# A change to a kernel

A Trainium2 kernel in Tile. Each change is traced through the code before it is run; then its result is given, and at the end why.

## The kernel

This version passes the check below. Parts that the changes do not touch are left out, as marked.

~~~python
# ... lines 1 to 5 stand in the diff
from concourse.masks import make_identity
from concourse._compat import with_exitstack
F32 = mybir.dt.float32
F16 = mybir.dt.float16
FP8 = mybir.dt.float8e4
I32 = mybir.dt.int32
AF = mybir.ActivationFunctionType
OP = mybir.AluOpType
AX = mybir.AxisListType
LN_EPS = 1e-5
L1_SLOPE = 0.01
L3_ALPHA = 0.2
L3_NEG = -1.0e12
C_OFF = 320
C_DIAG = 480
S_SCALE = 256.0
SUM_MAX = 1.0e30
LN_MAX = 11.5
LANES = ("m", "a", "c")
N_SCRATCH = {"m": 5, "a": 4, "c": 5}
N_ROW = {"m": 2, "a": 2, "c": 1}
N_HID = 6
MORE_OFF = 4
MORE_DIAG = 0
MAIN_US = 243.0
FIRST_US = 118.0
# ... lines 32 to 34 left out
def tile_four_gnn_layers(
    ctx: ExitStack,
    tc: tile.TileContext,
    x: bass.AP,
    adj: bass.AP,
    w0: bass.AP,
    b0: bass.AP,
    w1: bass.AP,
    b1: bass.AP,
    we1: bass.AP,
    be1: bass.AP,
    we2: bass.AP,
    be2: bass.AP,
    wu1: bass.AP,
    bu1: bass.AP,
    wu2: bass.AP,
    bu2: bass.AP,
    gamma: bass.AP,
    beta: bass.AP,
    w3: bass.AP,
    a3: bass.AP,
    out: bass.AP,
):
    nc = tc.nc
    B, N, D = x.shape
    P = 128
    T = N // P
    HALF = 512
    NH = N // HALF
    L = we1.shape[0]
    KB = wu1.shape[2] // P
    G = 32
    J = P // G
    Q = T // NH
    CK_OFF = (C_OFF + P - 1) // P
    CK_DIAG = (C_DIAG + P - 1) // P
    TAIL = C_OFF % P
    assert 2 * TAIL == P
    assert D == P and N % HALF == 0
# ... lines 74 to 144 stand in the diff
            for v in (we1_sb[:, l], be1_sb[:, l : l + 1]):
                nc.vector.tensor_scalar(v, v, unit[:, i, l : l + 1], None, op0=OP.mult)
    def flat(t):
        return t.rearrange("p t d -> p (t d)")
    def over_t(v, n=T):
# ... lines 150 to 161 stand in the diff
            tag, bufs = self.banks[self.turn_of % len(self.banks)]
            self.turn_of += 1
            return self.psum.tile([P, HALF], F32, tag=tag, name=name, bufs=bufs)
        def halves(self, name):
            for h in range(NH):
                ps = self.one(f"{name}_{h}").rearrange("p (t d) -> p t d", d=P)
                yield range(h * Q, (h + 1) * Q), ps
        def spread(self, src, name):
            n = src.shape[1]
            bn = self.small([P, T, 6], "bn", f"bn_{name}")[:, :n]
            for t in range(n):
                nc.vector.bn_stats(bn[:, t], src[:, t])
            st = self.small([P, 4, T], "stat", f"st_{name}")[:, :, :n]
            nc.vector.tensor_add(st[:, 0], bn[:, :, 1], bn[:, :, 4])
            nc.vector.tensor_sub(st[:, 1], bn[:, :, 1], bn[:, :, 4])
            nc.vector.tensor_add(st[:, 2], bn[:, :, 2], bn[:, :, 5])
            nc.vector.scalar_tensor_tensor(
                st[:, 1], st[:, 1], D / 4.0, st[:, 1], op0=OP.mult, op1=OP.mult
            )
            nc.vector.tensor_add(st[:, 1], st[:, 1], st[:, 2])
            nc.vector.tensor_scalar(st[:, 1], st[:, 1], 1.0 / D, LN_EPS, op0=OP.mult, op1=OP.add)
# ... lines 183 to 185 left out
        def normal(self, src, dst, func, name):
            rstd, mean, less = self.spread(src, name)
            nc.vector.scalar_tensor_tensor(less, mean, -1.0, rstd, op0=OP.mult, op1=OP.mult)
            for t in range(T):
                nc.scalar.activation(
                    dst[:, t], src[:, t], func, scale=rstd[:, t : t + 1], bias=less[:, t : t + 1]
                )
        def transposed(self, src, name, dst=None):
            dst = self.scratch(f"hT_{name}") if dst is None else dst
            for ts, ps in self.halves(f"tp_{name}"):
                for i, t in enumerate(ts):
                    nc.tensor.transpose(ps[:, i], src[:, t], ident)
# ... lines 198 to 203 left out
        def by_node(self, hT, w, name):
            for ts, ps in self.halves(f"bn_{name}"):
                for i, t in enumerate(ts):
                    nc.tensor.matmul(ps[:, i], hT[:, t], w, start=True, stop=True)
                yield slice(ts[0], ts[-1] + 1), ps
# ... lines 209 to 213 left out
        def neighbours(self, mat, z, name):
            ps = self.one(f"nb_{name}")[:, :D]
# ... lines 216 to 218 left out
        def both(self, hT, w, name):
            for t in range(0, hT.shape[1], 2):
                ps = self.one(f"bb_{name}_{t}").rearrange("p (t v d) -> p t v d", v=2, d=D)
# ... lines 222 to 226 left out
                yield slice(t, t + 2), ps
        def layer0_own(self, xt, name):
            hT = self.pre_ln(xt, f"0_{name}")
            z = self.scratch(f"z0_{name}")
            own = self.scratch(f"own_{name}")
            for sl, ps in self.both(hT, wT[:, 0:2], f"0_{name}"):
                nc.scalar.activation(z[:, sl], ps[:, :, 1], AF.Copy)
                nc.vector.tensor_add(own[:, sl], ps[:, :, 0], over_t(b0_bc, 2))
            return z, own
        def layer0_tile(self, t, mat, z, own, rdeg, name):
            ps = self.neighbours(mat, z, f"0_{name}_{t}")
            nc.vector.scalar_tensor_tensor(
                own[:, t], ps, rdeg[:, t : t + 1], own[:, t], op0=OP.mult, op1=OP.add
            )
        def layer0_end(self, xt, own):
            nc.vector.scalar_tensor_tensor(xt, own, 0.0, xt, op0=OP.max, op1=OP.add)
        def layer1(self, xt, strip, rdeg, name):
            hT = self.pre_ln(xt, f"1_{name}")
            yield 6
            z = self.scratch(f"z1_{name}")
            for sl, ps in self.by_node(hT, wT[:, 2], f"z1_{name}"):
                nc.scalar.activation(z[:, sl], ps, AF.Copy)
            o = self.scratch(f"o1_{name}")
            for t in range(T):
                ps = self.neighbours(strip(t), z, f"1_{name}_{t}")
                nc.vector.scalar_tensor_tensor(
                    o[:, t], ps, rdeg[:, t : t + 1], b1_bc, op0=OP.mult, op1=OP.add
                )
                yield 2
            nc.vector.scalar_tensor_tensor(o, o, L1_SLOPE, o, op0=OP.mult, op1=OP.max)
            nc.vector.tensor_add(xt, xt, o)
        def update(self, l, xf, xfT, msgT, dst, name):
            h2 = flat(self.scratch(f"h2s_{name}")).rearrange("p (k n) -> p k n", k=KB)
            for kb in range(KB):
                ps = self.one(f"h2_{name}_{kb}")
                for i, src in enumerate((xfT, msgT)):
                    nc.tensor.matmul(
                        ps, wu1_sb[:, l, i, kb * P : (kb + 1) * P], src,
# ... lines 265 to 267 left out
                yield 2
# ... lines 269 to 275 left out
            yield 2
            ps = self.one(f"tx_{name}").rearrange("p (t d) -> p t d", d=P)
            for t in range(Q):
                nc.tensor.transpose(ps[:, t], new[:, t], ident)
            nc.vector.tensor_add(dst, ps, xf)
            yield 1
            rstd, mean, _ = self.spread(dst, f"y_{name}")
            for t in range(Q):
                nc.vector.tensor_scalar(
                    dst[:, t], dst[:, t], mean[:, t : t + 1], rstd[:, t : t + 1],
                    op0=OP.subtract, op1=OP.mult,
                )
            yield 2
            nc.vector.tensor_mul(dst, dst, over_t(rows["gamma"][:, l], Q))
            nc.vector.tensor_add(dst, dst, over_t(rows["beta"][:, l], Q))
            yield 1
        def weights(self, e, at, total, name):
# ... lines 293 to 295 left out
            nmax = self.small([P, 1], "nmax", f"nmax_{name}")
            nc.vector.tensor_reduce(nmax, e, axis=AX.X, op=OP.max, negate=True)
            nc.scalar.activation(e, e, AF.Exp, bias=nmax, accum_out=total)
        def sums_seen(self, rsum, name):
            pass
        def layer3(self, xt, row, name):
            hT = self.pre_ln(xt, f"3_{name}")
            yield 6
            wh = self.scratch(f"wh_{name}")
            for sl, ps in self.by_node(hT, w3_sb, f"wh_{name}"):
                nc.scalar.activation(wh[:, sl], ps, AF.Copy)
            whT = self.scratch(f"whT_{name}")
            self.by_feature(hT, w3_sb, whT, f"whT_{name}")
            ps = self.one(f"wh1_ps_{name}")
            for t in range(T):
                nc.tensor.matmul(ps[:, t : t + 1], whT[:, t], a3_sb[:, 0:1], start=True, stop=True)
            wh1 = self.small([P, T], "wh1", f"wh1_{name}")
            nc.vector.tensor_copy(wh1, ps[:, :T])
            wh2 = self.scratch(f"wh2_{name}")
            self.by_feature(whT, a2_bc, wh2, f"wh2_{name}")
            wh2 = flat(wh2)
            yield 8
            o = self.scratch(f"o3_{name}")
            rsum = self.small([P, 2, T], "rsum", f"rsum_{name}")
            for t in range(T):
                at = row(t)
                own = at[:, t * P : (t + 1) * P]
                nc.vector.tensor_add(own, own, ident)
# ... lines 324 to 327 left out
                self.weights(e, at, rsum[:, 0, t : t + 1], f"{name}_{t}")
                attT = self.scratch(f"attT_{name}_{t}")
                for ks, ps in self.halves(f"attT_ps_{name}_{t}"):
                    for i, k in enumerate(ks):
                        nc.tensor.transpose(ps[:, i], e[:, k * P : (k + 1) * P], ident)
# ... lines 333 to 336 left out
                yield 5
# ... lines 338 to 340 left out
            nc.scalar.activation(neg, neg, AF.Exp)
            nc.vector.scalar_tensor_tensor(o, o, 0.0, neg, op0=OP.max, op1=OP.add)
            nc.vector.scalar_tensor_tensor(xt, o, -1.0, xt, op0=OP.add, op1=OP.add)
    OFF = [(t, s) for t in range(T) for s in range(t + 1, T)]
    BUCKETS = OFF + [(s, s) for s in range(T)]
    INDEX = {ts: i for i, ts in enumerate(BUCKETS)}
    RUNS = (
        ((3, 0, 3), (1, 0, 1)), ((2, 0, 2), (7, 4, 6)),
        ((4, 0, 4),), ((5, 0, 4),), ((6, 0, 4),), ((7, 0, 4),),
        ((6, 4, 6), (7, 6, 7), (5, 4, 5)),
    )
    GROUPS = [tuple((t, s) for s, lo, hi in g for t in range(lo, hi)) for g in RUNS]
    DIAG = [tuple((s, s) for s in range(h * Q, (h + 1) * Q)) for h in range(NH)]
    GROUPS = [DIAG[0], *GROUPS, DIAG[1]]
    SECOND = min(k for k, g in enumerate(GROUPS) if any(max(tu) >= Q for tu in g))
    FIRST = max(k for k, g in enumerate(GROUPS) if any(min(tu) < Q for tu in g))
    assert sorted(sum(GROUPS, ())) == sorted(BUCKETS)
# ... lines 358 to 364 stand in the diff
            nc.vector.scalar_tensor_tensor(e, e, L3_ALPHA, e, op0=OP.mult, op1=OP.max)
            nc.scalar.activation(e, e, AF.Exp)
            nc.vector.scalar_tensor_tensor(
                e, at, 0.0, e, op0=OP.is_gt, op1=OP.mult, accum_out=total
            )
        def sums_seen(self, rsum, name):
            seen = self.small([P, T], "seen", f"seen_{name}")
            nc.vector.tensor_tensor(seen, rsum[:, 0], rsum[:, 1], op=OP.max)
            nc.vector.tensor_scalar(seen, seen, SUM_MAX, None, op0=OP.is_le)
            one = self.small([P, 1], "seen1", f"seen1_{name}")
            nc.vector.tensor_reduce(one, seen, axis=AX.X, op=OP.min)
            nc.vector.tensor_tensor(self.fine, self.fine, one, op=OP.min)
    class Edges:
        def __init__(self, stack):
            self.work = stack.enter_context(tc.tile_pool(name="work", bufs=2))
            self.con = stack.enter_context(tc.tile_pool(name="con", bufs=1))
            self.hot = stack.enter_context(tc.tile_pool(name="hot", bufs=1))
            self.dram = stack.enter_context(
                tc.tile_pool(name="dram", bufs=2, space=bass.MemoryType.DRAM)
            )
            self.psum = stack.enter_context(
                tc.tile_pool(name="psum", bufs=1, space=bass.MemoryType.PSUM)
            )
            own = {"m": ("pre", 2), "a": ("a", 1), "c": ("c", 1)}
            self.m, self.a, self.c = (
                Lane(self.work, v, N_SCRATCH[v], self.psum, [own[v]]) for v in LANES
            )
# ... lines 392 to 398 stand in the diff
        def acc(self, h, name):
            ps = self.psum.tile([P, HALF], F32, tag=f"acc{h}", name=name)
            nc.tensor.matmul(ps, self.zero16, self.iota2, start=True, stop=True)
            return ps
        def constants(self):
            con = self.con
            self.eye16 = con.tile([P, P], F16, name="eye16")
            nc.vector.tensor_copy(self.eye16, ident)
            self.zero16 = con.tile([P, P], F16, name="zero16")
            nc.vector.memset(self.zero16, 0.0)
            self.ones16 = con.tile([P, 1], F16, name="ones16")
            nc.vector.memset(self.ones16, 1.0)
            self.iota2 = con.tile([P, HALF], F16, name="iota2")
            self.tri2 = con.tile([P, P], F16, name="tri2")
            self.low2 = con.tile([P, P], F16, name="low2")
            odd = con.tile([P, CK_DIAG], F32, name="odd")
            i0 = self.a.scratch("i0").bitcast(I32)[:, :Q]
            nc.gpsimd.iota(i0, pattern=[[2, HALF]], base=0, channel_multiplier=0)
            nc.vector.tensor_copy(self.iota2, i0)
            i1 = self.a.scratch("i1").bitcast(I32)[:, 0]
            nc.gpsimd.iota(i1, pattern=[[1, P]], base=0, channel_multiplier=-1)
            nc.vector.tensor_scalar(self.low2, i1, 0.0, 2.0, op0=OP.is_gt, op1=OP.mult)
            nc.vector.tensor_add(self.tri2, self.low2, ident)
            i2 = self.a.scratch("i2").bitcast(I32)[:, 0, :CK_DIAG]
            nc.gpsimd.iota(i2, pattern=[[2 * P, CK_DIAG]], base=1, channel_multiplier=2)
            nc.vector.tensor_copy(odd, i2)
            iota_off = con.tile([P, CK_OFF * P], F16, name="iota_off")
            nc.vector.tensor_copy(iota_off[:, :C_OFF], self.iota2[:, :C_OFF])
            nc.vector.tensor_copy(iota_off[:, C_OFF:], self.iota2[:, C_OFF - TAIL : C_OFF])
            odd_off = con.tile([P, CK_OFF], F32, name="odd_off")
            nc.vector.tensor_copy(odd_off, odd[:, :CK_OFF])
            last = odd_off[TAIL:, CK_OFF - 1 : CK_OFF]
# ... lines 431 to 436 stand in the diff
            self.be2 = con.tile([P, L], F32, name="be2_s")
# ... lines 438 to 455 stand in the diff
            for l in range(1, L):
                nc.vector.scalar_tensor_tensor(
                    lim[:, l : l + 1], top[:, l - 1, 0:1], LN_MAX, top[:, l - 1, 1:2],
                    op0=OP.mult, op1=OP.add,
                )
            mag = self.a.scratch("mag")[:, : 2 * L].rearrange("p (l h) d -> p l h d", h=2)
            nc.scalar.activation(mag, we1_sb, AF.Abs)
            ps = self.a.one("bound")
            for l in range(L):
                for h in range(2):
                    nc.tensor.matmul(
                        ps[:, 2 * l + h : 2 * l + h + 1], mag[:, l, h], lim[:, l : l + 1],
                        start=True, stop=True,
                    )
            bnd = work.tile([P, L], F32, tag="end", name="bnd")
            nc.vector.tensor_reduce(
                bnd, ps[:, : 2 * L].rearrange("p (l h) -> p l h", h=2), axis=AX.X, op=OP.add
            )
            nc.scalar.activation(lim, be1_sb, AF.Abs)
            nc.vector.tensor_add(bnd, bnd, lim)
            ps = self.a.one("bound_t")
            nc.tensor.transpose(ps[:L, :P], bnd, ident)
# ... lines 478 to 486 left out
            for i in range(2):
                nc.vector.tensor_scalar(
                    sel[:, i], ident[:L, :L], exp[:, 1 + i : 2 + i], None, op0=OP.mult
                )
            ones = work.tile([L, P], F32, tag="rank", name="ones")
            nc.vector.memset(ones, 1.0)
            ps = self.a.one("unit")
            nc.tensor.matmul(
                ps[:, : 2 * L], ones, sel.rearrange("k i l -> k (i l)"), start=True, stop=True
            )
            nc.vector.tensor_copy(unit.rearrange("p i l -> p (i l)"), ps[:, : 2 * L])
            scale_layer(0)
            self.be1 = self.con.tile([P, L, D], F32, name="be1_rows")
            for l in range(L):
                turn = self.a.scratch(f"turn_{l}")[:, 0]
                nc.vector.tensor_copy(turn, be1_sb[:, l : l + 1].to_broadcast([P, P]))
                ps = self.a.one(f"be1_{l}")
                nc.tensor.transpose(ps[:, :P], turn, ident)
                nc.vector.tensor_copy(self.be1[:, l], ps[:, :P])
        def load(self, lane, src, name):
            r = self.row(lane, name)
# ... lines 508 to 514 stand in the diff
            copy = self.dram.tile([P, T, P], F32, tag=tag, name=name)
            nc.sync.dma_start(copy, t)
            return copy
        def back(self, t, copy):
            nc.sync.dma_start(t, copy)
            return t
        def first(self, b):
            s = self.next = Batch()
            lane, name = self.a, f"{b}"
            xt = self.work.tile([P, T, D], F32, tag="x", name=f"x_{b}")
            nc.sync.dma_start(xt, x[b].rearrange("(t p) d -> p t d", p=P))
            z, own = lane.layer0_own(xt, name)
            yield 8
            s.adjT = self.dram.tile([N, N], F32, tag="adjT", name=f"adjT_{b}")
            has = self.work.tile([P, len(BUCKETS), P], FP8, tag="has", name=f"has_{b}", bufs=1)
            deg = self.work.tile([P, 2, T], F32, tag="deg", name=f"deg_{b}")
            rdeg = deg[:, 1]
            for t in range(T):
# ... lines 533 to 536 left out
                ct = self.load("a", self.columns(adj[b], t), f"ct_{b}_{t}")
                turned = lane.scratch(f"tn_{b}_{t}")
                nc.scalar.activation(turned, at, AF.Copy, accum_out=deg[:, 0, t : t + 1])
                nc.vector.reciprocal(rdeg[:, t : t + 1], deg[:, 0, t : t + 1])
                for ks, ps in lane.halves(f"tn_{b}_{t}"):
                    for i, k in enumerate(ks):
                        nc.tensor.transpose(ps[:, i], at[:, k], ident)
                    nc.scalar.activation(turned[:, ks[0] : ks[-1] + 1], ps, AF.Copy)
                nc.sync.dma_start(self.columns(s.adjT, t), turned)
                parts = [(INDEX[t, t], t, t + 1)]
                if t + 1 < T:
                    parts.append((INDEX[t, t + 1], t + 1, T))
# ... lines 549 to 553 left out
                yield 2
                lane.layer0_tile(t, ct, z, own, rdeg, name)
                yield 2
            lane.layer0_end(xt, own)
            self.count(s, has, name)
            yield 2
            yield from lane.layer1(
                xt, lambda t: self.load("a", self.columns(s.adjT, t), f"l1_{b}_{t}"), rdeg, name
            )
            s.xf = self.work.tile([P, T, D], F32, tag="xf0", name=f"xf0_{b}", bufs=1)
            s.xT = self.kept(lane.pre_ln(xt, f"2_{name}", dst=s.xf), "xT", f"xT0_{b}")
            s.x = self.kept(xt, "x", f"xk_{b}")
            yield 6
            yield from self.build(s, has, name)
        def count(self, s, has, name):
# ... lines 569 to 576 left out
            s.mid = self.work.tile([P, nb], F32, tag="mid", name=f"mid_{name}")
# ... lines 578 to 580 left out
            nc.vector.scalar_tensor_tensor(
                s.mid, po[:, :nb], -1.0, s.wid, op0=OP.mult, op1=OP.subtract
            )
            nc.vector.tensor_sub(end, s.cnt, s.mid)
            top = self.work.tile([P, 2], F32, tag="top", name=f"top_{name}")
            nc.vector.tensor_reduce(top[:, 0:1], end[:, :no], axis=AX.X, op=OP.max)
            nc.vector.tensor_reduce(top[:, 1:2], end[:, no:], axis=AX.X, op=OP.max)
            nc.vector.tensor_tensor(self.most, self.most, top, op=OP.max)
        def hot_tile(self, what, t, u, n, name):
            kind, bufs = ("d", T + MORE_DIAG) if t == u else ("o", len(OFF) + MORE_OFF)
            return self.hot.tile(
                [P, n], FP8, tag=f"{what}{kind}", name=f"{what}_{name}", bufs=bufs
            )
        def rows_hot(self, s, t, u, name):
            ck, i = slots(t, u)[1], INDEX[t, u]
            far = self.work.tile([P, HALF], F16, tag="far", name=f"far_{name}")
            nc.scalar.activation(
                far[:, : ck * P], self.iota[t == u][:, : ck * P], AF.Abs, bias=s.mid[:, i : i + 1]
            )
            on = self.hot_tile("on", t, u, ck * P, name)
            nc.vector.tensor_scalar(
                on, far[:, : ck * P], s.wid[:, i : i + 1], None, op0=OP.is_le, saturate=False
            )
            return on
        def turned(self, hot, ck, name):
            ps = self.a.one(name)
            for k in range(ck):
                nc.tensor.matmul(
                    ps[:, k * P : (k + 1) * P], hot[:, k * P : (k + 1) * P], self.eye16,
                    start=True, stop=True,
                )
# ... lines 612 to 617 stand in the diff
                for i, tu in enumerate(grp):
                    b = INDEX[tu]
                    nc.tensor.matmul(
                        pr[:, i], self.low2, s.cnt[:, b : b + 1].to_broadcast([P, P]),
                        start=True, stop=False,
                    )
                    nc.tensor.matmul(pr[:, i], has[:, b], self.tri2, start=False, stop=True)
                rank = self.work.tile([P, Q, P], F16, tag="rank", name=f"rank_{name}_{g}")
                nc.scalar.activation(rank, pr, AF.Copy)
                for i, (t, u) in enumerate(grp):
                    nm = f"{name}_{t}_{u}"
                    on = self.rows_hot(s, t, u, nm)
                    pn = self.turned(on, ck, f"pn_{nm}")
                    onT = self.hot_tile("onT", t, u, ck * P, nm)
                    nc.scalar.activation(onT, pn[:, : ck * P], AF.Copy, saturate=False)
                    pq = self.a.one(f"pq_{nm}").rearrange("p (k m) -> p k m", m=P)
                    for k in range(ck):
# ... lines 635 to 638 left out
                    nc.vector.tensor_tensor(
                        omT.rearrange("p (k m) -> p k m", m=P), pq[:, :ck],
                        self.odd[t == u][:, :, None].to_broadcast([P, ck, P]),
# ... lines 642 to 644 left out
                    om = self.hot_tile("om", t, u, c, nm)
                    nc.scalar.activation(om, pm[:, :c], AF.Copy, saturate=False)
                    s.on[t, u], s.om[t, u] = on, om
# ... lines 648 to 650 left out
                    yield 1.3
        def split(self, lane, l, h, xfT, name):
            self.parts[h] = parts = self.work.tile(
                [P, 2, Q, 2, D], F16, tag=f"part{h}", name=f"part_{name}_{h}", bufs=1
            )
            for sl, ps in lane.both(xfT, we1_sb[:, l], f"{name}_{h}"):
                nc.vector.tensor_add(ps[:, :, 1], ps[:, :, 1], over_t(self.be1[:, l], 2))
                nc.scalar.activation(parts[:, 0, sl], ps, AF.Copy)
                nc.vector.tensor_sub(parts[:, 1, sl], ps, parts[:, 0, sl])
                yield 1
        def round(self, s, l, name, before, after):
            msg = self.msg = [self.acc(0, f"msg_{name}_0"), None]
            self.late, parts, beside = [], [], before
            old, new = None, self.Group(self, s, l, 0, msg, name)
            def behind(i):
                if i == 0 and old:
                    old.scores()
                    parts.extend((old, part) for part in range(Q))
                elif parts:
                    g, part = parts.pop(0)
                    g.scatter(part)
                if len(self.late) > 1:
                    self.late.pop(0)()
            def flush():
# ... lines 675 to 680 stand in the diff
                    new = self.Group(self, s, l, k + 1, msg, name)
                if k == SECOND:
                    yield from beside
                    msg[1] = self.acc(1, f"msg_{name}_1")
                for i in range(Q):
                    g.gather(i)
                    if i == 0 and parts:
                        h, part = parts.pop(0)
                        h.scatter(part)
                    behind(i)
                    g.dots()
                    yield 2.8
                    if (k, i) == (FIRST + 2, 1):
                        flush()
                        beside = after()
                    yield from islice(beside, 2)
                g.ends()
                old = g
            for i in range(Q + 2):
                behind(i)
                yield 1
                yield from islice(beside, 2)
            flush()
            yield from beside
        class Group:
            def __init__(self, path, s, l, k, msg, name):
                self.path, self.s, self.l, self.xf, self.msg = path, s, l, s.xf, msg
                self.grp, self.name = GROUPS[k], f"{name}_{k}"
# ... lines 709 to 715 left out
                for i, (t, u) in enumerate(self.grp):
                    if i and self.grp[i - 1] == (t - 1, u):
                        self.runs[-1][1] = i + 1
                    else:
                        self.runs.append([i, i + 1])
            def load_adj(self):
                adjT = self.s.adjT
                self.adj = self.path.row("m", f"adj_{self.name}")
# ... lines 724 to 739 left out
            def gather(self, i):
                path, c = self.path, self.c
                t, u = self.grp[i]
                on, om = self.s.on[t, u], self.s.om[t, u]
                for d in range(self.nd):
                    pre = path.m.one(f"pre_{self.name}_{i}_{d}")
                    for v, node, hot in ((d, t, on), (1 - d, u, om)):
                        for k in range(2):
                            nc.tensor.matmul(
                                pre[:, :c], path.parts[node // Q][:, k, node % Q, v], hot[:, :c],
                                start=(hot is on and k == 0),
                                stop=(hot is om and k == 1),
                            )
                    if not self.diag:
                        hid = path.work.tile(
                            [P, 2, C_OFF], F16, tag="hid", name=f"hid_{self.name}_{i}_{d}", bufs=N_HID
# ... lines 756 to 764 left out
                    nc.vector.scalar_tensor_tensor(
                        hid[:, 1, :c], pre[:, :c], 0.0, hid[:, 0, :c], op0=OP.max, op1=OP.subtract
                    )
                    self.hid.append(hid)
            def dots(self):
                if self.sc is None:
                    self.sc = self.path.bank("sc", f"sc_{self.name}")
                while len(self.hid) - self.done >= J:
                    r = self.done // J
                    order = [(1, J - 1)] + [(0, g) for g in range(J)] + [(1, g) for g in range(J - 1)]
                    with ExitStack() as behind:
                        for n, (v, g) in enumerate(order):
                            ins = nc.tensor.matmul(
                                self.sc[g * G : (g + 1) * G, : self.c],
                                self.path.slide[:, self.l, G - 1 - r : 2 * G - 1 - r],
# ... lines 780 to 786 left out
            def ends(self):
                row, once = self.path.srow, self.c if self.diag else self.c - TAIL
                parts = [(row[:, :once], self.sc[:, :once])]
                if not self.diag:
                    parts.append((
                        row[:, once : self.ck * P].rearrange("p (i n) -> p i n", i=2),
                        self.sc[:, None, once : self.c].to_broadcast([P, 2, TAIL]),
                    ))
                for dst, src in parts:
                    nc.scalar.activation(
                        dst, src, AF.Tanh, bias=self.path.be2[:, self.l : self.l + 1],
                        scale=self.path.down[:, self.l : self.l + 1],
                    )
            def scores(self):
                path, ck, per, name = self.path, self.ck, self.per, self.name
                row = path.srow
                pt = path.bank("sc", f"pt_{name}")
                for k in range(ck):
                    nc.tensor.transpose(pt[:, k * P : (k + 1) * P], row[:, k * P : (k + 1) * P], ident)
                pt = pt[:, : ck * P].rearrange("p (c r) -> p c r", r=G)[:, :, :per]
                u = path.work.tile([P, CK_DIAG * J * 2], F32, tag="u", name=f"u_{name}")
# ... lines 808 to 810 left out
                nc.vector.scalar_tensor_tensor(
                    u2[:, :, :, 0], pt, S_SCALE, u2[:, :, :, 1], op0=OP.mult, op1=OP.subtract
# ... lines 813 to 818 left out
                for d in range(self.nd):
                    for i in range(Q):
# ... lines 821 to 827 left out
                        nc.vector.tensor_tensor(
                            pair[:, i % 2, :ck], right[:, :ck], v.to_broadcast([P, ck, P]), op=OP.mult
                        )
                        self.val[d, i] = pair[:, i % 2]
            def scatter(self, part):
                each = self.rows // Q
                for j in range(part * each, (part + 1) * each):
# ... lines 835 to 850 left out
                    if i == Q - 1:
# ... lines 852 to 858 left out
                        self.path.late.append(lambda d=d, upd=upd: self.messages(d, upd))
            def messages(self, d, upd):
# ... lines 861 to 867 left out
                if d:
                    for i, (t, u) in enumerate(self.grp):
# ... lines 870 to 878 left out
        def between(self, l, h, msg, old, oldT, xf, copy, name):
            lane = self.up[h]
            xT, msgT = self.halves_of(lane.scratch(f"xm_{name}"))
            self.back(xT, oldT)
            self.off(msg, msgT)
            yield from lane.update(l, old, xT, msgT, xf, name)
            xT = lane.scratch(f"xfT_{name}")[:, :Q]
            ps = lane.one(f"tp_{name}").rearrange("p (t d) -> p t d", d=P)
            for t in range(Q):
                nc.tensor.transpose(ps[:, t], xf[:, t], ident)
            nc.scalar.activation(xT, ps, AF.Copy)
            nc.sync.dma_start(copy, xT)
            yield 1
            yield from self.split(lane, l + 1, h, xT, name)
        def main(self, s, b):
            xT = self.back(self.m.scratch(f"xT_{b}"), s.xT)
            self.parts = [None] * NH
            for h, half in enumerate(self.halves_of(xT)):
                yield from self.split(self.m, 0, h, half, f"{b}")
            s.xf, s.xT = self.halves_of(s.xf), self.halves_of(s.xT)
            before = iter(())
            for l in range(L):
                name = f"{b}_{l}"
                if l + 1 == L:
                    yield from self.round(s, l, name, before, lambda: iter(()))
                    break
                xf = [
                    self.work.tile([P, Q, D], F32, tag=f"xf{l + 1}_{h}", name=f"xf_{name}_{h}", bufs=1)
# ... lines 907 to 915 left out
                yield from self.round(s, l, name, before, lambda: half(0))
# ... lines 917 to 920 left out
                self.off(self.msg[h], s.pairs[h][:, Q:])
        def last(self, s, b):
            def row(t):
                return flat(
                    self.load(
                        "c", adj[b, t * P : (t + 1) * P, :].rearrange("p (k n) -> p k n", n=P),
                        f"a3_{b}_{t}",
                    )
                )
            lane = self.c
            new = lane.scratch(f"y_{b}")
            for h, dst in enumerate(self.halves_of(new)):
                xT, msgT = self.halves_of(s.pairs[h])
                self.back(xT, s.xT[h])
                yield from lane.update(L - 1, s.xf[h], xT, msgT, dst, f"{b}_{L - 1}_{h}")
            xt = self.back(self.work.tile([P, T, D], F32, tag="x", name=f"xb_{b}"), s.x)
            nc.vector.tensor_add(xt, xt, new)
# ... lines 938 to 959 stand in the diff
            out_of = [[0.0, i, gen, us] for i, (gen, us) in enumerate(lanes)]
            while out_of:
                least = min(out_of, key=lambda v: v[:2])
                us = next(least[2], None)
                if us is None:
                    out_of.remove(least)
                else:
                    least[0] += us / least[3]
    class Pairs(Layers):
        def __init__(self, stack):
            work = stack.enter_context(tc.tile_pool(name="work_d", bufs=2))
            psum = stack.enter_context(
                tc.tile_pool(name="psum_d", bufs=2, space=bass.MemoryType.PSUM)
            )
            super().__init__(work, "", 12, psum, [("one", 2)])
            self.big = stack.enter_context(tc.tile_pool(name="big_d", bufs=1))
            self.n_row = 0
# ... lines 977 to 982 left out
        def edge(self, l, xf, xfT, name):
            aT = self.work.tile([P, T, P], F32, tag="aT", name=f"aT_{name}", bufs=1)
            self.by_feature(xfT, we1_sb[:, l, 0], aT, f"a_{name}")
            aT = flat(aT)
            nc.vector.tensor_scalar(aT, aT, be1_sb[:, l : l + 1], None, op0=OP.add)
            bT = self.work.tile([P, T, P], F32, tag="bT", name=f"bT_{name}", bufs=1)
            self.by_feature(xfT, we1_sb[:, l, 1], bT, f"b_{name}")
            bT = flat(bT)
            msg = self.psum.tile([P, NH, HALF], F32, tag="msg", name=f"msg_{name}", bufs=1)
            for mb in range(T):
                sc = self.psum.tile([P, NH, HALF], F32, tag="sc", name=f"sc_{name}_{mb}")
                for r in range(G):
                    hid = []
                    for j in range(J):
                        m = mb * P + j * G + r
                        h = flat(self.scratch(f"hid_{name}_{m}"))
                        self.pair_hidden(h, aT, bT[:, m : m + 1])
                        hid.append(h)
                    for h in range(NH):
                        for j in range(J):
                            nc.tensor.matmul(
                                sc[j * G : (j + 1) * G, h],
                                slide[:, l, G - 1 - r : 2 * G - 1 - r],
                                hid[j][:, h * HALF : (h + 1) * HALF],
                                start=(r == 0), stop=(r == G - 1),
                            )
                upd = self.work.tile([P, N], F32, tag="upd", name=f"upd_{name}_{mb}")
                nc.scalar.activation(
                    upd, sc.rearrange("p h n -> p (h n)"), AF.Sigmoid, bias=be2_bc[:, l : l + 1]
# ... lines 1012 to 1019 left out
        def batch(self, b):
            xb = x[bass.ds(b, 1)].rearrange("o (t p) d -> p (o t) d", p=P)
            ob = out[bass.ds(b, 1)].rearrange("o (t p) d -> p (o t) d", p=P)
            ab = adj[bass.ds(b, 1)].rearrange("o (t p) n -> p (o t) n", p=P)
            xt = self.work.tile([P, T, D], F32, tag="x", name="xd", bufs=1)
# ... lines 1025 to 1032 left out
            for k in range(T):
                for ts, ps in self.halves(f"aT_d_{k}"):
                    for i, t in enumerate(ts):
                        nc.tensor.transpose(ps[:, i], at[:, t, k * P : (k + 1) * P], ident)
# ... lines 1037 to 1039 left out
            z, own = self.layer0_own(xt, "d")
            for t in range(T):
                self.layer0_tile(t, at[:, :, t * P : (t + 1) * P], z, own, rdeg, "d")
            self.layer0_end(xt, own)
            for _ in self.layer1(xt, lambda t: adjT[:, :, t * P : (t + 1) * P], rdeg, "d"):
                pass
            xf = self.scratch("xf_d")
            xfT = self.pre_ln(xt, "2_d", dst=xf)
            for l in range(L):
# ... lines 1049 to 1053 left out
                for h in range(NH):
# ... lines 1055 to 1057 left out
                    ):
                        pass
# ... lines 1060 to 1063 left out
            for _ in self.layer3(xt, lambda t: at[:, t], "d"):
                pass
            nc.sync.dma_start(ob, xt)
    flag = const.tile([1, 1], I32, name="flag")
    with ExitStack() as stack:
# ... lines 1069 to 1071 left out
        nc.vector.tensor_scalar(over[:, 0:1], path.most[:, 0:1], 2.0 * C_OFF, None, op0=OP.is_gt)
        nc.vector.tensor_scalar(over[:, 1:2], path.most[:, 1:2], 2.0 * C_DIAG, None, op0=OP.is_gt)
        nc.vector.tensor_scalar(over[:, 2:3], path.c.fine, 0.5, None, op0=OP.is_lt)
# ... lines 1075 to 1079 left out
        nc.vector.tensor_scalar(flag, over[:1, 0:1], 0.5, None, op0=OP.is_gt)
    full = nc.values_load(
        flag[0:1, 0:1], min_val=0, max_val=1, skip_runtime_bounds_check_because="a flag of 0 or 1"
# ... lines 1083 to 1095 left out
def kernel(**inputs):
    import numpy as _np
    import concourse.bacc as _bacc
    import concourse.tile as _tile
    from concourse import mybir as _mybir
    from concourse.bass_utils import run_bass_kernel_spmd as _run
    nc = _bacc.Bacc("TRN2", target_bir_lowering=False, num_devices=1)
    arrays, args = {}, []
    for name in _INS:
        a = _np.ascontiguousarray(inputs[name])
        arrays[f"in_{name}_dram"] = a
        args.append(nc.dram_tensor(f"in_{name}_dram", a.shape, _mybir.dt.from_np(a.dtype), kind="ExternalInput").ap())
    for i, (shape, dtype) in enumerate(_OUTS):
        dt = _mybir.dt.from_np(_np.dtype(dtype))
        args.append(nc.dram_tensor(f"out_{i}_dram", shape, dt, kind="ExternalOutput").ap())
# ... lines 1111 to 1115 left out
~~~

## The check

Each version is built for the chip and then run in the instruction-level simulator with its race detector on. The run must end, and the outputs must be finite and agree with the reference within bounds. A version can fail by a data race, a semaphore race, a deadlock, NaN or inf, wrong values, a read of memory that it has not written, or a refusal by the build. The simulator fills memory that was never written with NaN and refuses most reads of bytes that still belong to an earlier tile. Tile gives a tile its slot at its first write; tiles of one tag take their slots in the order in which the code first writes them, while other ready work may be reordered; a deadlock over slots is found when the kernel is built.

## Change 1, to the kernel above

~~~diff
--- before.py
+++ after.py
@@ -1,5 +1,5 @@
 from contextlib import ExitStack
-from itertools import islice
+from itertools import chain, islice
 import concourse.bass as bass
 import concourse.tile as tile
 from concourse import mybir
@@ -74,71 +74,70 @@
     const = ctx.enter_context(tc.tile_pool(name="const", bufs=1))
     ident = const.tile([P, P], F32, name="ident")
     make_identity(nc, ident)
-    w3_sb = const.tile([P, D], F32, name="w3_sb")
-    nc.scalar.dma_start(w3_sb, w3)
-    a3_sb = const.tile([P, 2], F32, name="a3_sb")
-    nc.scalar.dma_start(a3_sb, a3.rearrange("(h d) o -> d (h o)", h=2))
+    w01_sb = const.tile([P, 3, D], F32, name="w01_sb")
+    nc.sync.dma_start(w01_sb[:, :2], w0.rearrange("o (h d) -> o h d", h=2))
+    nc.sync.dma_start(w01_sb[:, 2], w1)
+    b0_bc = const.tile([P, D], F32, name="b0_bc")
+    nc.scalar.dma_start(b0_bc, b0[None, :].broadcast_to([P, D]))
     we1_sb = const.tile([P, L, 2, D], F32, name="we1_sb")
+    we2_sb = const.tile([P, L], F32, name="we2_sb")
+    we2_rows = const.tile([P, L, D], F32, name="we2_rows")
+    be1_sb = const.tile([P, L], F32, name="be1_sb")
+    scale_sb = const.tile([P, L, 2], F32, name="scale_sb")
+    with nc.allow_non_contiguous_dma(reason="small columns of weights, once"):
+        nc.scalar.dma_start(we2_sb, we2.rearrange("l d o -> d (l o)"))
+        nc.scalar.dma_start(we2_rows, we2.rearrange("l d o -> (o l) d")[None].broadcast_to([P, L, D]))
+        nc.scalar.dma_start(be1_sb, be1.rearrange("l d -> d l"))
+        nc.scalar.dma_start(scale_sb[:, :, 0], gamma.rearrange("l d -> d l"))
+        nc.scalar.dma_start(scale_sb[:, :, 1], beta.rearrange("l d -> d l"))
+    for l in range(L):
+        nc.scalar.dma_start(we1_sb[:, l], we1[l].rearrange("(h d) e -> d h e", h=2))
+    b1_bc = const.tile([P, D], F32, name="b1_bc")
+    nc.scalar.dma_start(b1_bc, b1[None, :].broadcast_to([P, D]))
+    be2_bc = const.tile([P, L], F32, name="be2_bc")
+    nc.scalar.dma_start(be2_bc, be2.rearrange("l o -> o l").broadcast_to([P, L]))
     wu1_sb = const.tile([P, L, 2, KB * P], F32, name="wu1_sb")
     wu2_sb = const.tile([P, L, KB, D], F32, name="wu2_sb")
     for l in range(L):
-        nc.scalar.dma_start(we1_sb[:, l], we1[l].rearrange("(h d) e -> d h e", h=2))
         nc.scalar.dma_start(wu1_sb[:, l], wu1[l].rearrange("(h d) k -> d h k", h=2))
         nc.scalar.dma_start(wu2_sb[:, l], wu2[l].rearrange("(k p) d -> p k d", p=P))
-    we2_sb = const.tile([P, L], F32, name="we2_sb")
-    be1_sb = const.tile([P, L], F32, name="be1_sb")
     bu1_sb = const.tile([P, L, KB], F32, name="bu1_sb")
     bu2_sb = const.tile([P, L], F32, name="bu2_sb")
     with nc.allow_non_contiguous_dma(reason="small columns of weights, once"):
-        nc.scalar.dma_start(we2_sb, we2.rearrange("l d o -> d (l o)"))
-        nc.scalar.dma_start(be1_sb, be1.rearrange("l d -> d l"))
         nc.scalar.dma_start(bu2_sb, bu2.rearrange("l d -> d l"))
         for l in range(L):
             nc.scalar.dma_start(bu1_sb[:, l], bu1[l].rearrange("(k p) -> p k", p=P))
-    be2_bc = const.tile([P, L], F32, name="be2_bc")
-    nc.scalar.dma_start(be2_bc, be2.rearrange("l o -> o l").broadcast_to([P, L]))
-    b0_bc = const.tile([P, D], F32, name="b0_bc")
-    nc.scalar.dma_start(b0_bc, b0[None, :].broadcast_to([P, D]))
-    b1_bc = const.tile([P, D], F32, name="b1_bc")
-    nc.scalar.dma_start(b1_bc, b1[None, :].broadcast_to([P, D]))
     rows = {}
     for name, v in (("gamma", gamma), ("beta", beta)):
         rows[name] = const.tile([P, L, D], F32, name=f"{name}_bc")
         for l in range(L):
             nc.scalar.dma_start(rows[name][:, l], v[l : l + 1, :].broadcast_to([P, D]))
+    w3_sb = const.tile([P, D], F32, name="w3_sb")
+    nc.scalar.dma_start(w3_sb, w3)
+    a3_sb = const.tile([P, 2], F32, name="a3_sb")
+    nc.scalar.dma_start(a3_sb, a3.rearrange("(h d) o -> d (h o)", h=2))
     half_neg = const.tile([P, T], F32, name="half_neg")
     nc.vector.memset(half_neg, -0.5)
     a2_bc = const.tile([P, P], F32, name="a2_bc")
-    nc.vector.tensor_copy(a2_bc, a3_sb[:, 1:2].to_broadcast([P, P]))
     slide = const.tile([P, L, 2 * G - 1], F32, name="slide")
     nc.vector.memset(slide, 0.0)
-    with tc.tile_pool(name="fold", bufs=1) as fold:
-        mag = fold.tile([P, L, D], F32, name="we2_mag")
-        nc.scalar.dma_start(mag, we2.rearrange("l d o -> (o l) d")[None].broadcast_to([P, L, D]))
-        nc.scalar.activation(mag, mag, AF.Abs)
-        below = fold.tile([P, L], F32, name="below")
-        nc.vector.tensor_single_scalar(below, we2_sb, 0.0, op=OP.is_lt)
-        nc.vector.scalar_tensor_tensor(
-            slide[:, :, G - 1], we2_sb, 0.0, below, op0=OP.is_gt, op1=OP.subtract
-        )
-        nc.scalar.activation(below, we2_sb, AF.Abs)
-        nc.vector.tensor_mul(be1_sb, be1_sb, below)
+    wT = w01_sb
+    with tc.tile_pool(name="w_ps", bufs=1, space=bass.MemoryType.PSUM) as w_ps:
+        wT_ps = w_ps.tile([P, 3, P], F32, name="wT_ps")
+        for k in range(3):
+            nc.tensor.transpose(wT_ps[:, k], w01_sb[:, k], ident)
+        nc.vector.tensor_copy(wT, wT_ps)
+    def fold_weights():
+        nc.vector.tensor_copy(a2_bc, a3_sb[:, 1:2].to_broadcast([P, P]))
+        signs = slide[:, :, G - 1]
+        nc.scalar.activation(signs, we2_sb, AF.Sign)
+        nc.vector.tensor_mul(we2_sb, we2_sb, signs)
+        nc.vector.tensor_mul(be1_sb, be1_sb, we2_sb)
+        nc.scalar.activation(we2_rows, we2_rows, AF.Abs)
         for l in range(L):
             nc.vector.tensor_mul(
-                we1_sb[:, l], we1_sb[:, l], mag[:, l, None, :].to_broadcast([P, 2, D])
-            )
-    wT = const.tile([P, 3, D], F32, name="wT")
-    with tc.tile_pool(name="w_tmp", bufs=1) as w_tmp, tc.tile_pool(
-        name="w_ps", bufs=1, space=bass.MemoryType.PSUM
-    ) as w_ps:
-        w0_sb = w_tmp.tile([P, 2, D], F32, name="w0_sb")
-        nc.scalar.dma_start(w0_sb, w0.rearrange("o (h d) -> o h d", h=2))
-        w1_sb = w_tmp.tile([P, D], F32, name="w1_sb")
-        nc.scalar.dma_start(w1_sb, w1)
-        wT_ps = w_ps.tile([P, T, P], F32, name="wT_ps")
-        for k, src in enumerate((w0_sb[:, 0], w0_sb[:, 1], w1_sb)):
-            nc.tensor.transpose(wT_ps[:, k], src, ident)
-        nc.vector.tensor_copy(wT, wT_ps[:, :3])
+                we1_sb[:, l], we1_sb[:, l], we2_rows[:, l, None, :].to_broadcast([P, 2, D])
+            )
     unit = const.tile([P, 2, L], F32, name="unit")
     def scale_layer(i):
         for l in range(L):
@@ -150,12 +149,13 @@
         return v[:, None, :].to_broadcast([P, n, D])
     class Layers:
         def __init__(self, work, lane, n_scratch, psum, banks):
-            self.work, self.lane, self.n_scratch = work, lane, n_scratch
+            self.work, self.lane = work, lane
+            self.homes, self.home = [(f"h{lane}", n_scratch)], 0
             self.psum, self.banks, self.turn_of = psum, banks, 0
         def scratch(self, name):
-            return self.work.tile(
-                [P, T, P], F32, tag=f"h{self.lane}", name=name, bufs=self.n_scratch
-            )
+            tag, bufs = self.homes[self.home % len(self.homes)]
+            self.home += 1
+            return self.work.tile([P, T, P], F32, tag=tag, name=name, bufs=bufs)
         def small(self, shape, tag, name):
             return self.work.tile(shape, F32, tag=f"{tag}{self.lane}", name=name)
         def one(self, name):
@@ -358,7 +358,7 @@
     def slots(t, s):
         return (C_DIAG, CK_DIAG) if t == s else (C_OFF, CK_OFF)
     class Batch:
-        pass
+        builds = iter(())
     class Lane(Layers):
         fine = None
         def weights(self, e, at, total, name):
@@ -392,7 +392,7 @@
             self.up = [
                 Lane(self.work, "m", N_SCRATCH["m"], self.psum, [(f"acc{h}", 1)]) for h in range(NH)
             ]
-            self.alone = [own[v] for v in ("a", "m", "c", "m")]
+            self.own, self.rows_of, self.n_rows = own, {}, 0
             self.constants()
         def bank(self, tag, name):
             return self.psum.tile([P, HALF], F32, tag=tag, name=name)
@@ -431,6 +431,15 @@
             nc.vector.tensor_scalar(last, last, -2.0 * TAIL, None, op0=OP.add)
             self.iota = {True: self.iota2, False: iota_off}
             self.odd = {True: odd, False: odd_off}
+            self.c.fine = con.tile([P, 1], F32, name="fine")
+            nc.vector.memset(self.c.fine, 1.0)
+            self.srow = con.tile([P, CK_DIAG * P], F32, name="srow")
+            nc.vector.memset(self.srow, 0.0)
+            self.most = con.tile([P, 2], F32, name="most")
+            nc.vector.memset(self.most, 0.0)
+        def scaled(self):
+            con = self.con
+            fold_weights()
             self.scale_terms()
             self.slide = con.tile([P, L, 2 * G - 1], F16, name="slide16")
             nc.vector.tensor_copy(self.slide, slide)
@@ -438,18 +447,9 @@
             nc.vector.tensor_scalar(self.be2, be2_bc, 0.5, None, op0=OP.mult)
             self.down = con.tile([P, L], F32, name="down")
             nc.vector.tensor_scalar(self.down, unit[:, 1], 0.5, None, op0=OP.mult)
-            self.c.fine = con.tile([P, 1], F32, name="fine")
-            nc.vector.memset(self.c.fine, 1.0)
-            self.srow = con.tile([P, CK_DIAG * P], F32, name="srow")
-            nc.vector.memset(self.srow, 0.0)
-            self.most = con.tile([P, 2], F32, name="most")
-            nc.vector.memset(self.most, 0.0)
         def scale_terms(self):
             work = self.work
-            top = work.tile([P, L, 2], F32, tag="mid", name="top_x")
-            with nc.allow_non_contiguous_dma(reason="small columns of weights, once"):
-                nc.scalar.dma_start(top[:, :, 0], gamma.rearrange("l d -> d l"))
-                nc.scalar.dma_start(top[:, :, 1], beta.rearrange("l d -> d l"))
+            top = scale_sb
             nc.scalar.activation(top, top, AF.Abs)
             lim = work.tile([P, L], F32, tag="deg", name="lim_x")
             nc.vector.memset(lim, LN_MAX)
@@ -508,7 +508,15 @@
             nc.sync.dma_start(r, src)
             return r
         def row(self, lane, name):
-            return self.work.tile([P, T, P], F32, tag=f"row{lane}", name=name, bufs=N_ROW[lane])
+            homes = self.rows_of.get(lane, lane)
+            v = homes[self.n_rows % len(homes)]
+            self.n_rows += 1
+            return self.work.tile([P, T, P], F32, tag=f"row{v}", name=name, bufs=N_ROW[v])
+        def alone(self, lane, others):
+            v = lane.lane
+            lane.banks = [self.own[w] for w in others or v]
+            lane.homes = [(f"h{w}", N_SCRATCH[w]) for w in others or v]
+            self.rows_of[v] = others or v
         def columns(self, mat, t):
             return mat[:, t * P : (t + 1) * P].rearrange("(k p) n -> p k n", p=P)
         def kept(self, t, tag, name):
@@ -612,6 +620,7 @@
             return ps
         def build(self, s, has, name):
             s.on, s.onT, s.om, s.omT = {}, {}, {}, {}
+            yield 0
             for g, grp in enumerate(GROUPS):
                 c, ck = slots(*grp[0])
                 pr = self.a.one(f"pr_{name}_{g}").rearrange("p (k m) -> p k m", m=P)
@@ -675,6 +684,8 @@
                 while self.late:
                     self.late.pop(0)()
             for k in range(len(GROUPS)):
+                while any(tu not in s.om for g in GROUPS[: k + 2] for tu in g):
+                    yield next(s.builds)
                 g = new
                 g.load_adj()
                 if k + 1 < len(GROUPS):
@@ -938,22 +949,30 @@
             yield from lane.layer3(xt, row, f"{b}")
             nc.sync.dma_start(out[b].rearrange("(t p) d -> p t d", p=P), xt)
         def run(self):
-            own = self.a.banks, self.c.banks
-            self.a.banks = self.alone
-            for _ in self.first(0):
-                pass
-            self.a.banks = own[0]
+            self.alone(self.a, "amcam")
+            first = self.first(0)
+            next(first)
+            self.scaled()
+            for us in first:
+                if us == 0:
+                    break
+            self.alone(self.a, "")
+            self.a.banks = [self.own["c"], self.own["a"]]
+            self.next.builds = first
             done = None
             for b in range(B):
                 s = self.next
                 lanes = [(self.main(s, b), MAIN_US)]
                 if b:
+                    self.a.banks = [self.own["a"]]
                     lanes.append((self.last(done, b - 1), LAST_US))
                 if b + 1 < B:
-                    lanes.append((self.first(b + 1), FIRST_US))
+                    lanes.append((chain(s.builds, self.first(b + 1)), FIRST_US))
+                else:
+                    self.c.banks = [self.own["c"], self.own["a"]]
                 self.weave(lanes)
                 done = s
-            self.c.banks = self.alone
+            self.alone(self.c, "cmamc")
             for _ in self.last(done, B - 1):
                 pass
         def weave(self, lanes):
~~~

### Trace

**Step 1. Inventory.**
- Import: `chain` is added.
- Setup: DMAs are reordered; `w01_sb` [P,3,D] becomes `wT` in place; `we2_rows` and `scale_sb` are new const tiles; the `fold` and `w_tmp` pools go; folding moves to `fold_weights()`.
- `Layers`: scratch tags rotate over `homes`.
- `Batch.builds`: an empty iterator on the class.
- `Edges`: `own`, `rows_of` and `n_rows` appear; `scaled()` is split out of `constants()`; `top = scale_sb`.
- `row`/`alone`: row tags, scratch tags and PSUM banks may be borrowed.
- `build` yields 0 first; `round` pulls `s.builds`.
- `run`: batch 0's build is woven with main.

**Step 2. In-place `wT`.** The DMAs fill `w01_sb[:, :2]` and `w01_sb[:, 2]`. Three transposes read it into `wT_ps` [P,3,P] F32, which is 1536 bytes and fits one 2 KiB bank. Then `nc.vector.tensor_copy(wT, wT_ps)` overwrites the source. Could the copy overtake a transpose? It reads all three outputs, so it follows all three transposes, and the overwrite is a tracked WAR on one tile. Slices 0, 1 and 2 keep their former meaning. Closed.

**Step 3. Fold arithmetic.** The old centre of `slide` was (w>0) − (w<0), which is the sign. Now `activation(signs, we2_sb, AF.Sign)` writes `slide[:, :, G - 1]`, F32 in SBUF, after the memset of `slide`. Sign is among the functions the Trainium skill lists for ScalarE, with the tightest budget. `tensor_mul(we2_sb, we2_sb, signs)` gives |w|, and `tensor_mul(be1_sb, be1_sb, we2_sb)` matches the old product with `below`. `we2_rows` is loaded by the same broadcast as the old `mag`, made absolute, and multiplied into `we1_sb`. Does something else read the raw `we2_sb`? No printed line does; the edge code of both paths uses `slide`. All operands are SBUF, from partition 0.

**Step 4. Writers before readers.** `a2_bc` is now written only in `fold_weights()`, and its reader is `layer3`. `self.slide`, `self.be2`, `self.down` and `self.be1` are set in `scaled()`, and their readers are `dots`, `ends` and `split`, all in main. `run` calls `next(first)`, which executes `layer0_own` up to `yield 8`; that needs `wT`, `b0_bc` and the lane helpers only. Then `self.scaled()` runs, before any main. `fine`, `srow` and `most` stay in `constants()`. `scale_terms` takes the bound from `we1_sb` after `fold_weights()`, as before. `scale_sb[:, :, 0]` is gamma and `[:, :, 1]` beta, the same layout as the old `top`. The fallback's `slide` and `we1_sb` are folded as well, since `run` precedes it. This holds.

**Step 5. Scratch homes in `first(0)`.** `alone(self.a, "amcam")` gives tags ha(4), hm(5), hc(5), ha(4), hm(5). `constants()` took three scratches under ha, so the counter stands at 3 and the next goes to ha, then hm, then ha again. Can a tag be filled by tiles still needed? Lane a passed with 4 slots in all, so at most four live tiles suffice for its own code. In between, `scaled()` adds `mag` and `turn_l` while `z` and `own` live; each of these dies at once. Even if every live tile fell on one tag, `z` and `own` occupy two of at least four slots. The `bufs` given for each tag equals `N_SCRATCH` everywhere, so no tag gets two sizes.

**Step 6. Rows in `first(0)`.** `rows_of["a"]` is "amcam" with bufs a 2, m 2, c 1. The left-out lines 533–536 define `at`; if it is also a row, `at` and `ct` take neighbouring positions: a/m, c/a, m/a, m/c and so on. Only the wrap m→a joins the ends, and these differ. So c's single slot never holds two live tiles. `layer1` uses one strip at a time. For `last`, "cmamc" wraps c→c on one buffer: tile t+1 waits for row t, whose last reader is `weights` of t, earlier in program order. No cycle.

**Step 7. PSUM banks.** After the break, `self.a.banks` is [c, a], each of one buffer. In `build`, `pr` is closed by `nc.scalar.activation(rank, pr, AF.Copy)` before `pn`; `pn` by the `onT` copy before `pq`; `pq` by the `omT` write before `pm`. Does lane c contend? At b=0 no `last` runs. At b≥1, `self.a.banks = [self.own["a"]]` comes before the new lanes. In the final batch c takes [c, a], while lane a has no `first`, and for b≥1 `builds` is empty. With B = 1, c is idle until `last`, after the weave. Sharing is through tags, so the slots order it. Closed.

**Step 8. Generators.** `for us in first: if us == 0: break` stops at the new `yield 0`; the printed yields before it are 8, 2, 6. `first` stays referenced, so it is not closed. -style list aside, by then `s.xf`, `s.xT`, `s.x`, `count` and `s.om = {}` are done, among them what `main` reads at its head.

First trip, k=0: the guard covers `GROUPS[:2]`, so `next(s.builds)` repeats until both are in `s.om`. Middle trip, k=4: groups 0 to 5 are required. Last trip: the slice covers all. Could `next` raise StopIteration with an entry missing? Every bucket sets `s.om[t, u]` before `yield 1.3`, so after the final bucket the guard is false. The same generator also sits in `chain(s.builds, self.first(b + 1))`, but both consumers run from `weave` one at a time, so it is never re-entered; an exhausted one passes on to `first(1)`. For b≥1 the previous weave ran `first` to its end, so `s.om` is full and the guard never pulls the empty iterator.

Could `Group(k+1)` read hot tiles before they exist? It is made after the guard that includes k+1. Group 0 is made before the guard; its lines 709–715 are left out, and the printed initialiser reads only `s.xf` and `GROUPS`.

**Step 9. Slots across lanes.** Main of batch 0 now waits on lane a's build. Does that build wait on main? Batch 0 takes 28 of 32 "o" slots and 8 of 8 "d" slots per kind, all fresh. `far`, `rank` and `has` belong to lane a. `first(1)` follows the builds in program order, so its `has` (bufs=1) waits only on earlier work. The hm and hc tiles borrowed by `first(0)` have their last readers before `yield 0`. Lane a's waits on main for `xf0` and hot slots lie in `first(1)`, which main of batch 0 does not need. No cycle.

**Step 10. Final `last`.** The homes c, m, a, m, c hold 5, 5 and 4. In `layer3`, `wh`, `wh2` and `o` live across the loop with a few per-tile scratches; lane c passed with five in all. Position a comes once in five, so its four slots do not fill with long-lived tiles.

**Step 11. Space.** Const grows by `we2_rows`, L·512 bytes, and by `scale_sb`, a few bytes; the dropped pools were transient. The total cannot be formed, since several work tiles lie in left-out lines. `top_x` leaving "mid" and `lim_x` under "deg" change no maximum that matters. A small risk remains.

**Step 12. Weighing.** No fault was found. The riskiest new access is the gather from `s.on`/`s.om` while batch 0's build is still under way; `while any(tu not in s.om for g in GROUPS[: k + 2] for tu in g):` closes it. Next comes the growth in SBUF of L·512 bytes and a little more, which cannot be added up. The forecast is that the version passes; a refusal for space or a slot deadlock would be the likeliest miss.

Verdict before the run: it passes the check (chance of passing: 82 in 100).

### Result

The version passed the check. It also gave the right result on a Trainium2 chip.

## Why change 1 passed

A near version deadlocked:

~~~text
DeadlockException: Deadlock detected!
Tile a3_0_1_8061 (needed by I-8062, InstDMACopy from kernel.py::508) is waiting for a slot of tag 'rowc' of pool 'work' (bufs=1); all of that tag's slots are held by a3_0_0_7864.
Tile xb_0_7053 (needed by I-7054, InstDMACopy from kernel.py::527) is waiting for a slot of tag 'x' of pool 'work' (bufs=2); all of that tag's slots are held by x_1_809, x_2_6004.
Tile has_1_1123 (needed by I-1145, InstTensorTensor from kernel.py::558) is waiting for a slot of tag 'has' of pool 'work' (bufs=1); all of that tag's slots are held by has_0_293.
[cut]
~~~

From that version to this one:

~~~diff
--- before.py
+++ after.py
@@ -1,4 +1,4 @@
 from contextlib import ExitStack
-from itertools import islice
+from itertools import chain, islice
 import concourse.bass as bass
 import concourse.tile as tile
@@ -968,5 +968,5 @@
                     lanes.append((self.last(done, b - 1), LAST_US))
                 if b + 1 < B:
-                    lanes.append((self.first(b + 1), FIRST_US))
+                    lanes.append((chain(s.builds, self.first(b + 1)), FIRST_US))
                 else:
                     self.c.banks = [self.own["c"], self.own["a"]]
~~~

The easiest place to break was the order in which batch 0's remaining build and batch 1's `first` are traced. `has` is one tile of `bufs=1`; `has_0` is read by `nc.tensor.matmul(pr[:, i], has[:, b], self.tri2, start=False, stop=True)` until the last group is built. `chain(s.builds, self.first(b + 1))` makes lane a use up the rest of that build before any instruction of `first(1)` exists, while the guard in `round` may pull the same generator sooner.

The near version lacks only that line's `chain`. There `first(1)` could be traced while batch 0's build was pulled only by `round`. The message shows `has_1_1123` waiting on the single slot held by `has_0_293`. Likely the cycle closes through lane a's shared tags: `first(1)` has bank tiles that come earlier in code order than those the rest of the build needs (the printed `build` takes no rows), and these earlier tiles wait on `has_1`. The message does not print that pair. The waits of `xb_0_7053` on `x` (held by `x_1_809` and `x_2_6004`) and of `a3_0_1_8061` on `rowc` look like later parts of the same jam. The deciding rule, first writes of a tag in code order, is from the statement of the check; the slots held are from the message.

The trace in hindsight. Steps 8 and 9 decided it: step 9's "`first(1)` follows the builds in program order, so its `has` (bufs=1) waits only on earlier work" is what `chain` provides and what the near version lost. Step 12 named the `while any(tu not in s.om` guard as the closing line; the near version has that guard too, so it alone is not enough. Recounted: 28 of 32 and 8 of 8 slots, groups 0 to 5 at k=4, and 1536 bytes all hold. Steps 4, 6, 7, 10 and 11 rested partly on left-out lines; step 12's size needs `L`, whose value is not printed. The pass settles the doubts on SBUF space and slot deadlock; the chip run gave the right result.

To carry over. When a generator's remainder is woven with the next batch's generator and both take slots of the same tags, check that every reader of a `bufs=1` tile of the old batch that needs such a slot is traced before the next batch's first write of the `bufs=1` tag, and not only that the consumer's guard holds.
